# Layer-norm statistics computed in two parts in the embed, mix-out and attention phases

A Trainium2 kernel in raw Bass, reviewed for correctness before it was run.

## The reference

~~~python
import numpy as np
import jax
import jax.numpy as jnp
def _softmax(x, axis=-1):
    return jax.nn.softmax(x, axis=axis)
def _gelu(x):
    return jax.nn.gelu(x, approximate=True)
def _silu(x):
    return jax.nn.silu(x)
def _sigmoid(x):
    return jax.nn.sigmoid(x)
def _layernorm(x, axis=-1, eps=1e-05):
    m = jnp.mean(x, axis=axis, keepdims=True)
    v = jnp.var(x, axis=axis, keepdims=True)
    return (x - m) / jnp.sqrt(v + eps)
def _scatter_add(tgt, idx, src, axis=0):
    return tgt.at[idx].add(src)
def _segment_sum(src, seg, n):
    return jax.ops.segment_sum(src, seg, n)
kernel_name = 'mk_early_fusion_d1_tok_img768_r4_7585da'
def setup_inputs(seed: int=0):
    np.random.seed(seed)
    _w = jnp.asarray
    def _rec_inputs():
        import jax
        import jax.numpy as jnp
        _rk = jax.random.key(seed)
        x = -0.000222058 + 0.999998 * jax.random.normal(jax.random.fold_in(_rk, 1), (8, 3, 96, 96), jnp.float32)
        txt = -5.78238e-05 + 0.554219 * jax.random.normal(jax.random.fold_in(_rk, 2), (8, 512, 192), jnp.float32)
        return (x, txt)
    x, txt = _rec_inputs()
    def _L0_tok_setup():
        import jax, jax.numpy as jnp
        import numpy as np
        from jax import lax
        N_BITS = 4
        PATCH = 16
        def _hilbert_points(p):
            n = 1 << p
            pts = np.zeros((n * n, 2), dtype=np.int32)
            for d in range(n * n):
                t, x, y, s = (d, 0, 0, 1)
                while s < n:
                    rx = 1 & t // 2
                    ry = 1 & (t ^ rx)
                    if ry == 0:
                        if rx == 1:
                            x = s - 1 - x
                            y = s - 1 - y
                        x, y = (y, x)
                    x += s * rx
                    y += s * ry
                    t //= 4
                    s *= 2
                pts[d, 0] = x
                pts[d, 1] = y
            return pts
        _INDEX_MAP = _hilbert_points(N_BITS)
        key = jax.random.key(seed)
        k1, k2 = jax.random.split(key)
        x = jax.random.normal(k1, (128, 3, 64, 64), dtype=jnp.float32)
        W = jax.random.normal(k2, (192, 3, PATCH, PATCH), dtype=jnp.float32) * 0.02
        b = jnp.zeros((192,), dtype=jnp.float32)
        return {'x': x, 'W': W, 'b': b}
    _L0_tok_all = _L0_tok_setup()
    _L0_tok_in = {k: v for k, v in _L0_tok_all.items() if k in ('W', 'b')}
    del _L0_tok_all
    def _L0_attn_setup():
        import jax, jax.numpy as jnp
        import numpy as np
        def depthwise_conv1d(x, w, pad):
            return jax.lax.conv_general_dilated(x, w, window_strides=(1,), padding=[(pad, pad)], dimension_numbers=('NCH', 'OIH', 'NCH'), feature_group_count=x.shape[1])
        key = jax.random.key(seed)
        ks = jax.random.split(key, 6)
        B, L, D, F = (2, 512, 192, 64)
        return {'x': jax.random.normal(ks[0], (B, L, D), jnp.float32), 'w_in': jax.random.normal(ks[1], (D, 4 * D), jnp.float32) * D ** (-0.5), 'b_in': jnp.zeros((4 * D,), jnp.float32), 'w_filt': jax.random.normal(ks[2], (F, D), jnp.float32) * F ** (-0.5), 'b_filt': jnp.zeros((D,), jnp.float32), 'w_short': jax.random.normal(ks[3], (D, 1, 3), jnp.float32) * 0.5, 'b_short': jnp.zeros((D,), jnp.float32), 'w_out': jax.random.normal(ks[4], (D, D), jnp.float32) * D ** (-0.5), 'b_out': jnp.zeros((D,), jnp.float32)}
    _L0_attn_all = _L0_attn_setup()
    _L0_attn_in = {k: v for k, v in _L0_attn_all.items() if k in ('w_in', 'b_in', 'w_filt', 'b_filt', 'w_short', 'b_short', 'w_out', 'b_out')}
    del _L0_attn_all
    def _L0_ffn_setup():
        import jax, jax.numpy as jnp
        import numpy as np
        DIM = 192
        HEADS = 12
        HIDDEN = 768
        E = 8
        TOPK = 2
        EPS = 1e-05
        def _ln(x, g, b):
            m = x.mean(-1, keepdims=True)
            v = jnp.mean((x - m) ** 2, axis=-1, keepdims=True)
            return (x - m) * jax.lax.rsqrt(v + EPS) * g + b
        key = jax.random.key(seed)
        ks = jax.random.split(key, 10)
        s = 0.02
        return {'x': jax.random.normal(ks[0], (8, 256, DIM), jnp.float32), 'ln1_g': jnp.ones((DIM,), jnp.float32), 'ln1_b': jnp.zeros((DIM,), jnp.float32), 'qkv_w': jax.random.normal(ks[1], (DIM, 3 * DIM), jnp.float32) * s, 'proj_w': jax.random.normal(ks[2], (DIM, DIM), jnp.float32) * s, 'proj_b': jnp.zeros((DIM,), jnp.float32), 'ln2_g': jnp.ones((DIM,), jnp.float32), 'ln2_b': jnp.zeros((DIM,), jnp.float32), 'gate_w': jax.random.normal(ks[3], (DIM, E), jnp.float32) * s, 'gate_b': jnp.zeros((E,), jnp.float32), 'w1': jax.random.normal(ks[4], (E, DIM, HIDDEN), jnp.float32) * s, 'b1': jnp.zeros((E, HIDDEN), jnp.float32), 'w2': jax.random.normal(ks[5], (E, HIDDEN, DIM), jnp.float32) * s, 'b2': jnp.zeros((E, DIM), jnp.float32)}
    _L0_ffn_all = _L0_ffn_setup()
    _L0_ffn_in = {k: v for k, v in _L0_ffn_all.items() if k in ('ln1_g', 'ln1_b', 'qkv_w', 'proj_w', 'proj_b', 'ln2_g', 'ln2_b', 'gate_w', 'gate_b', 'w1', 'b1', 'w2', 'b2')}
    del _L0_ffn_all
    return {'x': x, 'txt': txt, 'L0_tok_W': _L0_tok_in['W'], 'L0_tok_b': _L0_tok_in['b'], 'L0_attn_w_in': _L0_attn_in['w_in'], 'L0_attn_b_in': _L0_attn_in['b_in'], 'L0_attn_w_filt': _L0_attn_in['w_filt'], 'L0_attn_b_filt': _L0_attn_in['b_filt'], 'L0_attn_w_short': _L0_attn_in['w_short'], 'L0_attn_b_short': _L0_attn_in['b_short'], 'L0_attn_w_out': _L0_attn_in['w_out'], 'L0_attn_b_out': _L0_attn_in['b_out'], 'L0_ffn_ln1_g': _L0_ffn_in['ln1_g'], 'L0_ffn_ln1_b': _L0_ffn_in['ln1_b'], 'L0_ffn_qkv_w': _L0_ffn_in['qkv_w'], 'L0_ffn_proj_w': _L0_ffn_in['proj_w'], 'L0_ffn_proj_b': _L0_ffn_in['proj_b'], 'L0_ffn_ln2_g': _L0_ffn_in['ln2_g'], 'L0_ffn_ln2_b': _L0_ffn_in['ln2_b'], 'L0_ffn_gate_w': _L0_ffn_in['gate_w'], 'L0_ffn_gate_b': _L0_ffn_in['gate_b'], 'L0_ffn_w1': _L0_ffn_in['w1'], 'L0_ffn_b1': _L0_ffn_in['b1'], 'L0_ffn_w2': _L0_ffn_in['w2'], 'L0_ffn_b2': _L0_ffn_in['b2']}
def reference(x, txt, L0_tok_W, L0_tok_b, L0_attn_w_in, L0_attn_b_in, L0_attn_w_filt, L0_attn_b_filt, L0_attn_w_short, L0_attn_b_short, L0_attn_w_out, L0_attn_b_out, L0_ffn_ln1_g, L0_ffn_ln1_b, L0_ffn_qkv_w, L0_ffn_proj_w, L0_ffn_proj_b, L0_ffn_ln2_g, L0_ffn_ln2_b, L0_ffn_gate_w, L0_ffn_gate_b, L0_ffn_w1, L0_ffn_b1, L0_ffn_w2, L0_ffn_b2):
    import jax
    import jax.numpy as jnp
    def _L0_tok_ref(x, W, b):
        import jax, jax.numpy as jnp
        import numpy as np
        from jax import lax
        N_BITS = 4
        PATCH = 16
        def _hilbert_points(p):
            n = 1 << p
            pts = np.zeros((n * n, 2), dtype=np.int32)
            for d in range(n * n):
                t, x, y, s = (d, 0, 0, 1)
                while s < n:
                    rx = 1 & t // 2
                    ry = 1 & (t ^ rx)
                    if ry == 0:
                        if rx == 1:
                            x = s - 1 - x
                            y = s - 1 - y
                        x, y = (y, x)
                    x += s * rx
                    y += s * ry
                    t //= 4
                    s *= 2
                pts[d, 0] = x
                pts[d, 1] = y
            return pts
        _INDEX_MAP = _hilbert_points(N_BITS)
        y = lax.conv_general_dilated(x, W, window_strides=(PATCH, PATCH), padding='VALID', dimension_numbers=('NCHW', 'OIHW', 'NCHW'))
        y = y + b[None, :, None, None]
        ix = jnp.asarray(_INDEX_MAP[:, 0])
        iy = jnp.asarray(_INDEX_MAP[:, 1])
        flat = y[:, :, ix, iy]
        return jnp.transpose(flat, (0, 2, 1))
    def _L0_attn_ref(x, w_in, b_in, w_filt, b_filt, w_short, b_short, w_out, b_out):
        import jax, jax.numpy as jnp
        import numpy as np
        def depthwise_conv1d(x, w, pad):
            return jax.lax.conv_general_dilated(x, w, window_strides=(1,), padding=[(pad, pad)], dimension_numbers=('NCH', 'OIH', 'NCH'), feature_group_count=x.shape[1])
        B, L, D = x.shape
        F = w_filt.shape[0]
        x_short = depthwise_conv1d(x.transpose(0, 2, 1), w_short, 1).transpose(0, 2, 1) + b_short
        proj = x @ w_in + b_in
        x_proj, z_proj, v1, v2 = jnp.split(proj, 4, axis=-1)
        z = jax.nn.silu(z_proj)
        t = jnp.arange(L, dtype=jnp.float32)[:, None]
        f = jnp.arange(F, dtype=jnp.float32)[None, :]
        pos_basis = jnp.sin(t * f / F)
        filt = (pos_basis @ w_filt + b_filt).T
        conv = depthwise_conv1d(x_proj.transpose(0, 2, 1), filt[:, None, :], L // 2)[:, :, :L]
        y = conv.transpose(0, 2, 1) * v1 * v2 * z
        return (y + x_short) @ w_out + b_out
    def _L0_ffn_ref(x, ln1_g, ln1_b, qkv_w, proj_w, proj_b, ln2_g, ln2_b, gate_w, gate_b, w1, b1, w2, b2):
        import jax, jax.numpy as jnp
        import numpy as np
        DIM = 192
        HEADS = 12
        HIDDEN = 768
        E = 8
        TOPK = 2
        EPS = 1e-05
        def _ln(x, g, b):
            m = x.mean(-1, keepdims=True)
            v = jnp.mean((x - m) ** 2, axis=-1, keepdims=True)
            return (x - m) * jax.lax.rsqrt(v + EPS) * g + b
        B, S, D = x.shape
        hd = D // HEADS
        h = _ln(x, ln1_g, ln1_b)
        qkv = (h @ qkv_w).reshape(B, S, 3, HEADS, hd).transpose(2, 0, 3, 1, 4)
        q, k, v = (qkv[0], qkv[1], qkv[2])
        att = jax.nn.softmax(jnp.einsum('bhqd,bhkd->bhqk', q, k) * hd ** (-0.5), axis=-1)
        o = jnp.einsum('bhqk,bhkd->bhqd', att, v).transpose(0, 2, 1, 3).reshape(B, S, D)
        x = x + o @ proj_w + proj_b
        h2 = _ln(x, ln2_g, ln2_b).reshape(B * S, D)
        logits = h2 @ gate_w + gate_b
        wts, sel = jax.lax.top_k(logits, TOPK)
        wts = jax.nn.softmax(wts.astype(jnp.float32), axis=-1).astype(x.dtype)
        cw = (jax.nn.one_hot(sel, E, dtype=x.dtype) * wts[..., None]).sum(axis=1)
        res = jnp.zeros_like(h2)
        for e in range(E):
            he = jax.nn.gelu(h2 @ w1[e] + b1[e], approximate=False)
            res = res + cw[:, e:e + 1] * (he @ w2[e] + b2[e])
        return x + res.reshape(B, S, D)
    h = _L0_tok_ref(x, L0_tok_W, L0_tok_b)
    h = jnp.concatenate([h, txt], axis=1)
    h = h + _L0_attn_ref(_layernorm(h, axis=-1), L0_attn_w_in, L0_attn_b_in, L0_attn_w_filt, L0_attn_b_filt, L0_attn_w_short, L0_attn_b_short, L0_attn_w_out, L0_attn_b_out)
    h = h + _L0_ffn_ref(_layernorm(h, axis=-1), L0_ffn_ln1_g, L0_ffn_ln1_b, L0_ffn_qkv_w, L0_ffn_proj_w, L0_ffn_proj_b, L0_ffn_ln2_g, L0_ffn_ln2_b, L0_ffn_gate_w, L0_ffn_gate_b, L0_ffn_w1, L0_ffn_b1, L0_ffn_w2, L0_ffn_b2)
    return h
_drawn_inputs = setup_inputs
def setup_inputs(seed=0):
    import zlib
    import numpy as np
    out = dict(_drawn_inputs(seed))
    spreads = {'L0_tok_b': (0.0, 0.1),
     'L0_attn_b_in': (0.0, 0.1),
     'L0_attn_b_filt': (0.0, 0.1),
     'L0_attn_b_short': (0.0, 0.8),
     'L0_attn_b_out': (0.0, 0.8),
     'L0_ffn_ln1_g': (1.0, 0.6),
     'L0_ffn_ln1_b': (0.0, 0.8),
     'L0_ffn_proj_b': (0.0, 0.8),
     'L0_ffn_ln2_g': (1.0, 0.6),
     'L0_ffn_ln2_b': (0.0, 0.8),
     'L0_ffn_gate_b': (0.0, 0.8),
     'L0_ffn_b1': (0.0, 0.8),
     'L0_ffn_b2': (0.0, 0.8)}
    factors = {'L0_ffn_qkv_w': 8.0,
     'L0_ffn_proj_w': 8.0,
     'L0_ffn_gate_w': 8.0,
     'L0_ffn_w1': 8.0,
     'L0_ffn_w2': 8.0}
    for name, (base, spread) in spreads.items():
        noise = np.random.default_rng([zlib.crc32(name.encode()), seed]).standard_normal(out[name].shape)
        drawn = base * np.exp(spread * noise) if base else spread * noise
        out[name] = jnp.asarray(drawn.astype(out[name].dtype))
    for name, factor in factors.items():
        out[name] = (out[name] * factor).astype(out[name].dtype)
    return out
~~~

## The kernel before

This version passed the check below.

Parts that the change does not touch are left out, as marked.

~~~python
from contextlib import ExitStack
import numpy as np
import concourse.bass as bass
from concourse import mybir
F32 = mybir.dt.float32
BF16 = mybir.dt.bfloat16
U32 = mybir.dt.uint32
I32 = mybir.dt.int32
ALU = mybir.AluOpType
ACT = mybir.ActivationFunctionType
AX = mybir.AxisListType
P = 128
B, C, IMG, PATCH, D = 8, 3, 96, 16, 192
GRID = IMG // PATCH
NPATCH = GRID * GRID
N_IMG, N_TXT = 256, 512
S = N_IMG + N_TXT
TB = S // P
NT = B * TB
T_IMG = N_IMG // P
KPATCH = C * PATCH * PATCH
KP = KPATCH // P
HALF = D // 2
FREQ = 64
EPS = 1e-5
CH = 16
NCHUNK = D // CH
TG = 4
TROW = 384
HB = TB // 2
HEADS, HD = 12, 16
GH = 4
NG = HEADS // GH
QH = S // 2
SPLIT = 6 * HD
AUG = 3
KROWS = SPLIT + AUG
VW = HD + 1
E, TOPK, HID = 8, 2, 768
KH = HID // P
NSLOT = NT * TOPK + E
SPARE = 2 * E * P
# ... lines 43 to 59 left out
def shape_tables():
# ... lines 61 to 86 left out
    }
def col(n, width):
    return bass.ds(n * width, width)
class Core:
    def __init__(self, nc, a, out, ctx):
        self.nc, self.a, self.out, self.ctx = nc, a, out, ctx
        def sb(name, shape, dt=F32):
            return ctx.enter_context(nc.sbuf_tensor(name, shape, dt))
# ... lines 95 to 105 left out
        self.ps = ctx.enter_context(nc.psum_tensor("ps", [P, 8, 512], F32))
        self.filt_dram = nc.dram_tensor("filt_rows", (D, TROW), F32, kind="Internal").ap()
        self.slot_x = nc.dram_tensor("slot_x", ((E * NT + 2 * E) * P, D + 1), F32, kind="Internal").ap()
        self.tok_y = nc.dram_tensor("tok_y", (TOPK * NT * P + SPARE, D), F32, kind="Internal").ap()
        self.weight = sb("expert_weight", [P, TOPK, NT])
        self.b2 = sb("expert_b2", [P, E, D])
        self.tile_expert = sb("tile_expert", [P, NSLOT], I32)
        self.tile_at = sb("tile_at", [P, NSLOT], I32)
        self.W1 = self.XS[0:HALF + 1, :].rearrange("p (e c n) -> p e c n", e=E, c=2)
        self.W2 = self.GY[:, :].rearrange("p (e j n) -> p e j n", e=E, j=KH)
def rsqrt_on_pool(nc, pool, core, var_set, step, rstd_set):
    pool.wait_ge(var_set, 1)
    nc.gpsimd.tensor_scalar(core.rstd[:, :], core.var[:, :], EPS, None, ALU.add).then_inc(step, 1)
    pool.wait_ge(step, 1)
    nc.gpsimd.tensor_tensor(core.rstd[:, :], core.rstd[:, :], core.powers[:, :], ALU.pow).then_inc(rstd_set, 1)
def all_stats(nc, dve, core, src, st_set):
    with dve.Fori(0, B) as b:
        for i in range(TB):
            n = b * TB + i
            nc.vector.bn_stats(core.stats[:, col(n, 6)], src[:, col(n, D)]).then_inc(st_set, 1)
def mean_and_var(nc, dve, core, st_set, step, var_set):
    st = core.stats[:, :].rearrange("p (n k) -> p n k", k=6)
    even, odd, sq_even, sq_odd = st[:, :, 1], st[:, :, 4], st[:, :, 2], st[:, :, 5]
    dve.wait_ge(st_set, NT)
    nc.vector.tensor_tensor(core.mean[:, :], even, odd, ALU.add).then_inc(step, 1)
    nc.vector.tensor_tensor(core.dif[:, :], even, odd, ALU.subtract).then_inc(step, 1)
    nc.vector.tensor_tensor(core.var[:, :], sq_even, sq_odd, ALU.add).then_inc(step, 1)
    dve.wait_ge(step, 3)
    nc.vector.tensor_scalar(core.mean[:, :], core.mean[:, :], 0.5, None, ALU.mult).then_inc(step, 1)
    nc.vector.scalar_tensor_tensor(core.dif[:, :], core.dif[:, :], 0.25, core.dif[:, :], ALU.mult, ALU.mult).then_inc(step, 1)
    dve.wait_ge(step, 5)
    nc.vector.scalar_tensor_tensor(core.var[:, :], core.var[:, :], 1.0 / D, core.dif[:, :], ALU.mult, ALU.add).then_inc(var_set, 1)
def embed_phase(core):
    nc, a, H, ps = core.nc, core.a, core.H, core.ps
    with ExitStack() as ctx:
        def sb(name, shape, dt=F32):
            return ctx.enter_context(nc.sbuf_tensor(name, shape, dt))
        def sem(name):
            return ctx.enter_context(nc.semaphore(name))
        patches = sb("patches", [P, KP * B * NPATCH])
        wtok = sb("wtok", [P, KP * D])
# ... lines 147 to 149 left out
        basis = sb("basis", [FREQ + 1, 2 * P - 1])
        wfilt = sb("wfilt_bias", [FREQ + 1, D])
        rows = sb("filter_rows", [HALF, 2, TROW])
        filt_in, tok_in, pick_in, txt_in = sem("e_filt_in"), sem("e_tok_in"), sem("e_pick_in"), sem("e_txt_in")
        filt_mm, rows_set, rows_zero, rows_out = sem("e_filt_mm"), sem("e_rows_set"), sem("e_rows_zero"), sem("e_rows_out")
        emb_mm, emb_set, tok_mm, tok_set = sem("e_emb_mm"), sem("e_emb_set"), sem("e_tok_mm"), sem("e_tok_set")
        st_set, dve_step, var_set, pool_step, rstd_set = sem("e_st_set"), sem("e_dve_step"), sem("e_var_set"), sem("e_pool_step"), sem("e_rstd_set")
        powers_set = sem("e_powers_set")
        h_tiles = H[:, :].rearrange("p (b i c) -> p b i c", b=B, i=TB)
        with nc.Block() as block:
            @block.sync
            def _(sp):
                sp.dma_start(wfilt[0:FREQ, :], a["w_filt"]).then_inc(filt_in, 16)
                sp.dma_start(wfilt[FREQ:FREQ + 1, :], a["b_filt"].rearrange("(a c) -> a c", a=1)).then_inc(filt_in, 16)
                sp.dma_start(basis[:, :], a["basis"]).then_inc(filt_in, 16)
                sp.dma_start(wtok[:, :], a["wtok"]).then_inc(tok_in, 16)
                sp.dma_start(patches[:, :], a["patches"]).then_inc(tok_in, 16)
                sp.dma_start(tokb[:, :], a["tok_b"].rearrange("(a c) -> a c", a=1).broadcast_to((2 * NPATCH, D))).then_inc(tok_in, 16)
                sp.dma_start(pick[:, :], a["pick"]).then_inc(pick_in, 16)
                sp.wait_ge(rows_out, 16)
            @block.scalar
            def _(act):
                act.dma_start(core.ident[:, :], a["ident"]).then_inc(pick_in, 16)
                for b in range(B):
                    act.dma_start(h_tiles[:, b, T_IMG:TB, :], a["txt"][b].rearrange("(i p) c -> p i c", p=P)).then_inc(txt_in, 16)
                act.wait_ge(rows_set, 2)
                act.dma_start(core.filt_dram.rearrange("(h c) t -> c h t", h=2), rows[:, :, :]).then_inc(rows_out, 16)
            @block.gpsimd
            def _(pool):
                nc.gpsimd.memset(rows[:, :, :], 0.0).then_inc(rows_zero, 1)
                nc.gpsimd.memset(core.powers[:, :], -0.5).then_inc(powers_set, 1)
                pool.wait_ge(powers_set, 1)
                rsqrt_on_pool(nc, pool, core, var_set, pool_step, rstd_set)
                pool.wait_ge(rstd_set, 1)
            @block.tensor
            def _(pe):
                pe.wait_ge(filt_in, 48)
                for h in range(2):
                    nc.tensor.matmul(ps[0:HALF, h, 0:2 * P - 1], wfilt[:, h * HALF:(h + 1) * HALF], basis[:, :],
                                     start=True, stop=True).then_inc(filt_mm, 1)
                pe.wait_ge(tok_in, 48)
                for m in range(4):
                    for k in range(KP):
                        off = k * B * NPATCH + m * 2 * NPATCH
                        last = nc.tensor.matmul(ps[0:2 * NPATCH, 2 + m % 2, 0:D], patches[:, off:off + 2 * NPATCH],
                                                wtok[:, k * D:(k + 1) * D], start=(k == 0), stop=(k == KP - 1))
                    last.then_inc(emb_mm, 1)
                    if m >= 1:
                        pe.wait_ge(emb_set, m)
# ... lines 199 to 201 left out
                    b, i = t // T_IMG, t % T_IMG
                    m, r = b // 2, b % 2
                    if t >= 4:
                        pe.wait_ge(tok_set, t - 3)
                    off = (r * T_IMG + i) * P
                    nc.tensor.matmul(ps[:, 4 + t % 4, 0:D], pick[:, off:off + P], emb[:, m * D:(m + 1) * D],
                                     start=True, stop=True).then_inc(tok_mm, 1)
            @block.vector
            def _(dve):
                dve.wait_ge(rows_zero, 1)
                for h in range(2):
                    dve.wait_ge(filt_mm, h + 1)
                    nc.vector.tensor_copy(rows[:, h, 0:P - 1], ps[0:HALF, h, 0:P - 1])
                    nc.vector.tensor_copy(rows[:, h, 2 * P - 1:3 * P - 1], ps[0:HALF, h, P - 1:2 * P - 1]).then_inc(rows_set, 1)
                for m in range(4):
                    dve.wait_ge(emb_mm, m + 1)
                    nc.vector.tensor_tensor(emb[:, m * D:(m + 1) * D], ps[0:2 * NPATCH, 2 + m % 2, 0:D], tokb[:, :],
                                            ALU.add).then_inc(emb_set, 1)
                for t in range(B * T_IMG):
                    b, i = t // T_IMG, t % T_IMG
                    dve.wait_ge(tok_mm, t + 1)
                    nc.vector.tensor_copy(h_tiles[:, b, i, :], ps[:, 4 + t % 4, 0:D]).then_inc(tok_set, 1)
                dve.wait_ge(tok_set, B * T_IMG)
                dve.wait_ge(txt_in, 16 * B)
                all_stats(nc, dve, core, H, st_set)
                mean_and_var(nc, dve, core, st_set, dve_step, var_set)
def project_phase(core):
    nc, a, H, ps = core.nc, core.a, core.H, core.ps
    with ExitStack() as ctx:
        def sb(name, shape, dt=F32):
            return ctx.enter_context(nc.sbuf_tensor(name, shape, dt))
        def sem(name):
            return ctx.enter_context(nc.semaphore(name))
        w_in = sb("w_in", [HALF + 1, 2, 4 * D])
        hn = sb("hn", [P, 2, D])
# ... lines 237 to 243 left out
        XS = core.XS[0:HALF, :].rearrange("p (c t) -> p c t", c=2)
        with nc.Block() as block:
# ... lines 246 to 251 left out
            def _(pool):
                nc.gpsimd.memset(hnT[0:HALF, :, :, 0:1], 0.0).then_inc(edges, 1)
                nc.gpsimd.memset(hnT[0:HALF, :, :, S + 1:S + 2], 0.0).then_inc(edges, 1)
            @block.vector
            def _(dve):
                def norm(n, u):
                    nc.vector.tensor_scalar(hn[:, u, :], H[:, col(n, D)], core.mean[:, bass.ds(n, 1)],
                                            core.rstd[:, bass.ds(n, 1)], ALU.subtract, ALU.mult).then_inc(hn_set, 1)
                def gate(n, u):
                    dve.wait_ge(sz_set, n + 1)
                    nc.vector.tensor_tensor(szv[:, u, :], sz[:, u, :], ps[:, 2 + u, D:2 * D], ALU.mult).then_inc(szv_set, 1)
                    dve.wait_ge(szv_set, n + 1)
                    nc.vector.tensor_tensor(core.GY[:, col(n, D)], szv[:, u, :], ps[:, 4 + u, 0:D], ALU.mult).then_inc(g_set, 1)
                def short_conv(b, w, k):
                    tap, c = k // 2, k % 2
# ... lines 267 to 270 left out
                    else:
                        dve.wait_ge(xs_step, b * 6 + k)
                        nc.vector.scalar_tensor_tensor(out, hnT[0:HALF, w, c, tap:tap + S], wsh[:, c, tap:tap + 1], out,
                                                       ALU.mult, ALU.add).then_inc(xs_step, 1)
                def batch(b, w, first, last):
                    for i in range(TB):
                        n, u = b * TB + i, i % 2
# ... lines 278 to 302 left out
            def _(pe):
                def transpose(n, u):
                    pe.wait_ge(hn_set, n + 1)
                    for c in range(2):
                        last = nc.tensor.transpose(ps[0:HALF, u, c * P:(c + 1) * P], hn[:, u, c * HALF:(c + 1) * HALF], core.ident[:, :])
                    last.then_inc(t_ready, 1)
                def batch(b, w, last):
                    for i in range(TB):
                        n, u = b * TB + i, i % 2
# ... lines 312 to 342 left out
def conv_phase(core):
    nc, a, ps = core.nc, core.a, core.ps
    with ExitStack() as ctx:
        def sb(name, shape, dt=F32):
            return ctx.enter_context(nc.sbuf_tensor(name, shape, dt))
        def sem(name):
            return ctx.enter_context(nc.semaphore(name))
# ... lines 350 to 363 left out
        CHAINS = [(0, (0, 1, 2), 0), (1, (5, 4, 3), 5), (0, (3,), 1), (1, (2,), 4), (0, (4,), 2), (1, (1,), 3)]
        with nc.Block() as block:
# ... lines 366 to 379 left out
            def _(pool):
                nc.gpsimd.memset(xc[:, :, :, :], 0.0).then_inc(xc_zero, 1)
                pool.wait_ge(xc_zero, 1)
                with pool.Fori(0, NCHUNK) as q:
                    pool.wait_ge(toep_free, q * TG + TG)
                    for half in range(2):
                        src = x4[:, :, HB * (1 - half):HB * (2 - half), bass.ds(q * CH, CH)].rearrange("p b i c -> p c i b")
                        dst = xc[:, :, half, 0:HB * B].rearrange("p c (i b) -> p c i b", i=HB)
                        nc.gpsimd.tensor_copy(dst, src).then_inc(xc_set, 1)
            @block.tensor
            def _(pe):
# ... lines 391 to 435 left out
            def _(act):
                act.sem_inc(edge_set, 2)
                with act.Fori(0, NCHUNK) as q:
                    act.wait_ge(toep_free, q * TG + 2 * TG)
                    for half in range(2):
                        act.wait_ge(y_free, q * 2 + (half + 1))
                        src = ps[:, 2 + half, :].rearrange("p (g t) -> p g t", g=TG)[:, :, ::-1]
                        nc.scalar.activation(edge[:, half, :, :], src, ACT.Copy).then_inc(edge_set, 1)
            @block.vector
            def _(dve):
                dve.sem_inc(y_free, 2)
                dve.wait_ge(tab_in, 80)
                with dve.Fori(0, NCHUNK) as q:
                    for k, (bank, _, out) in enumerate(CHAINS):
# ... lines 450 to 452 left out
                        w = wf[:, bass.ds(q * CH, CH)].rearrange("p (a c) -> p a c", a=1).broadcast_to((P, B, CH))
                        nc.vector.tensor_tensor(dst, src, w, ALU.mult).then_inc(zw_set, 1)
                    for half in range(2):
                        dve.wait_ge(y_ready, q * 2 + (half + 1))
                        src = ps[:, 4 + half, :].rearrange("p (c k) -> p c k", k=32)[:, :, 0:HB * B]
                        src = src.rearrange("p c (i b) -> p b i c", i=HB)
                        y = g4[:, :, half * HB:(half + 1) * HB, bass.ds(q * CH, CH)]
                        nc.vector.tensor_tensor(y, src, y, ALU.mult).then_inc(y_free, 1)
def mix_out_phase(core):
    nc, a, H, ps = core.nc, core.a, core.H, core.ps
    with ExitStack() as ctx:
        def sb(name, shape, dt=F32):
            return ctx.enter_context(nc.sbuf_tensor(name, shape, dt))
        def sem(name):
            return ctx.enter_context(nc.semaphore(name))
# ... lines 468 to 476 left out
        XS = core.XS[0:HALF, :].rearrange("p (c t) -> p c t", c=2)
        NP = NT // 2
        with nc.Block() as block:
            @block.sync
            def _(sp):
                sp.dma_start(w_out[0:HALF, :, :], a["w_out"].rearrange("(c k) n -> k c n", c=2)).then_inc(w_ready, 16)
                sp.dma_start(w_out[HALF:HALF + 1, 1, :], a["b_out"].rearrange("(a c) -> a c", a=1)).then_inc(w_ready, 16)
            @block.gpsimd
            def _(pool):
                nc.gpsimd.memset(sT[HALF:HALF + 1, :, :, :], 1.0).then_inc(ones, 1)
                pool.wait_ge(ones, 1)
                with pool.Fori(0, B) as b:
                    pool.wait_ge(var_set, b + 1)
                    nc.gpsimd.tensor_tensor(rstd[:, :], var[:, :], core.powers[:, 0:TB], ALU.pow).then_inc(rstd_set, 1)
                rsqrt_on_pool(nc, pool, core, var2_set, pool_step2, rstd2_set)
                pool.wait_ge(rstd2_set, 1)
            @block.scalar
            def _(act):
                for u in range(2):
                    nc.scalar.activation(yt[:, u, :], core.GY[:, col(u, D)], ACT.Copy).then_inc(yt_set, 1)
                with act.Fori(1, NP) as i:
                    for u in range(2):
                        act.wait_ge(t_ready, i * 2 + (u - 1))
                        nc.scalar.activation(yt[:, u, :], core.GY[:, col(i * 2 + u, D)], ACT.Copy).then_inc(yt_set, 1)
            @block.tensor
            def _(pe):
                def transpose(n, u):
# ... lines 504 to 506 left out
                    mm.then_inc(t_ready, 1)
                def pair(i, last):
                    for u in range(2):
                        n = i * 2 + u
# ... lines 511 to 523 left out
            def _(dve):
                dve.sem_inc(h_set, 2)
                def add_short(n, u):
                    dve.wait_ge(t_ready, n + 1)
                    nc.vector.tensor_tensor(sT[0:HALF, u, :, :], ps[0:HALF, u, 0:2 * P].rearrange("p (c t) -> p c t", c=2),
                                            XS[:, :, col(n, P)], ALU.add).then_inc(sT_set, 1)
                def resid(n, u):
                    dve.wait_ge(o_ready, n + 1)
                    dve.wait_ge(h_set, n + 2)
                    nc.vector.tensor_tensor(H[:, col(n, D)], ps[:, 2 + u, 0:D], H[:, col(n, D)], ALU.add).then_inc(h_set, 1)
                def stat_h(n, i):
                    nc.vector.bn_stats(stats[:, i, :], H[:, col(n, D)]).then_inc(st_set, 1)
                def moments(b):
                    def then(k, op):
                        op.then_inc(dve_step, 1)
                        if k in (3, 5, 6):
                            dve.wait_ge(dve_step, b * 6 + k)
                    even, odd, sq_even, sq_odd = stats[:, :, 1], stats[:, :, 4], stats[:, :, 2], stats[:, :, 5]
                    dve.wait_ge(st_set, b * TB + TB)
                    then(1, nc.vector.tensor_tensor(mean[:, :], even, odd, ALU.add))
                    then(2, nc.vector.tensor_tensor(dif[:, :], even, odd, ALU.subtract))
# ... lines 545 to 547 left out
                    then(6, nc.vector.scalar_tensor_tensor(var[:, :], var[:, :], 1.0 / D, dif[:, :], ALU.mult, ALU.add))
                    nc.vector.tensor_scalar(var[:, :], var[:, :], EPS, None, ALU.add).then_inc(var_set, 1)
                def norm_h(b, i):
                    if i == 0:
                        dve.wait_ge(rstd_set, b + 1)
                    n = b * TB + i
                    nc.vector.tensor_scalar(core.XA[:, col(n, D)], H[:, col(n, D)], mean[:, i:i + 1], rstd[:, i:i + 1],
                                            ALU.subtract, ALU.mult).then_inc(x_set, 1)
                def stat_x(b, i):
                    n = b * TB + i
                    dve.wait_ge(x_set, n + 1)
                    nc.vector.bn_stats(core.stats[:, col(n, 6)], core.XA[:, col(n, D)]).then_inc(st2_set, 1)
                NORM = {2: (0,), 3: (1, 2), 4: (3, 4), 5: (5,)}
                MEASURE = {3: (0,), 4: (1, 2), 5: (3, 4)}
                def batch(b, before, last):
                    for i in range(TB):
                        n = b * TB + i
                        if not (last and i == TB - 1):
                            add_short(n + 1, (i + 1) % 2)
                        resid(n, i % 2)
                        if i > 0:
                            stat_h(n - 1, i - 1)
                        elif before > 0:
                            stat_h(n - 1, TB - 1)
                            if before > 1:
                                stat_x(b - 2, TB - 1)
                            moments(b - 1)
                        if before > 0:
                            for k in NORM.get(i, ()):
                                norm_h(b - 1, k)
                            for k in MEASURE.get(i, ()):
                                stat_x(b - 1, k)
                add_short(0, 0)
                batch(0, 0, False)
                batch(1, 1, False)
                with dve.Fori(2, B - 1) as b:
                    batch(b, 2, False)
                batch(B - 1, 2, True)
                dve.wait_ge(h_set, NT + 2)
                stat_h(NT - 1, TB - 1)
                stat_x(B - 2, TB - 1)
                moments(B - 1)
                for i in range(TB):
                    norm_h(B - 1, i)
                for i in range(TB):
                    stat_x(B - 1, i)
                mean_and_var(nc, dve, core, st2_set, dve_step2, var2_set)
def attention_phase(core):
    nc, a, ps = core.nc, core.a, core.ps
    X = core.XA
    with ExitStack() as ctx:
        def sb(name, shape, dt=F32):
            return ctx.enter_context(nc.sbuf_tensor(name, shape, dt))
        def sem(name):
            return ctx.enter_context(nc.semaphore("a_" + name))
        QS = core.XS[0:KROWS, 0:HEADS * S // 2].bitcast(BF16).rearrange("p (h t) -> p h t", h=HEADS)
        KS = core.XS[0:KROWS, HEADS * S // 2:HEADS * S].bitcast(BF16).rearrange("p (h t) -> p h t", h=HEADS)
        PT2 = core.XS[:, HEADS * S:NT * P * 2].rearrange("p (u h t) -> p u h t", u=2, h=GH)
        V = core.GY[:, 0:TB * HEADS * 32].rearrange("p (i h c) -> p i h c", i=TB, h=HEADS)
        at = TB * HEADS * 32
        VN = core.GY[:, at:at + TB * D].rearrange("p (i c) -> p i c", i=TB)
        at += TB * D
        PT = [PT2[:, 0], PT2[:, 1], core.GY[:, at:at + GH * QH].rearrange("p (h t) -> p h t", h=GH)]
# ... lines 611 to 617 left out
        R = sb("qk_rest", [P, 3, S])
# ... lines 619 to 624 left out
        O = sb("attn_out", [P, TB, D])
        oT = sb("attn_outT", [HALF + 1, 2, 2, P])
        qk_dram = nc.dram_tensor("qk_parts", (3, 2 * D, S), BF16, kind="Internal").ap()
# ... lines 628 to 635 left out
        MICRO = 2 * TB
        M_ALL = NG * MICRO
        UNITS = GH * TB * 2
        MAXIMA = UNITS + 1
        AHEAD = 16
        SB, XB = 3, 2
        JOBS = TB + 1 + 6
        PREP_AT = 1
        MIDDLE = {PREP_AT + TB + 4 + 2 * t: t for t in range(3)}
        B6 = {1: "o21"} | {2 + j: f"tail{j}" for j in range(TB + 1)} | {
            9: "m1", 10: "o00", 13: "o01", 19: "o10", 20: "m2", 25: "o11", 31: "o20", 32: "m0"}
        ORDER = list(B6.values())
        LATE = TB + 2
# ... lines 649 to 657 left out
        with nc.Block() as block:
            @block.sync
            def _(sp):
# ... lines 661 to 668 left out
                def load(g):
                    hs = slice(g * GH, (g + 1) * GH)
                    row = 0
                    for part, times in ((0, 3), (1, 2), (2, 1)):
                        for _ in range(times):
                            src = qk_dram[part, g * GH * HD:(g + 1) * GH * HD, :].rearrange("(h r) t -> r h t", h=GH)
                            sp.dma_start(QS[row:row + HD, hs, :], src).then_inc(qk_in[g], 16)
                            row += HD
                    row = 0
                    for n in (3, 2, 1):
                        for part in range(n):
                            src = qk_dram[part, D + g * GH * HD:D + (g + 1) * GH * HD, :].rearrange("(h r) t -> r h t", h=GH)
                            sp.dma_start(KS[row:row + HD, hs, :], src).then_inc(qk_in[g], 16)
                            row += HD
                def maxima_in(b, g):
# ... lines 684 to 716 left out
            def _(pool):
                nc.gpsimd.memset(KS[SPLIT:KROWS, :, :], 1.0).then_inc(const_set, 1)
                pool.wait_ge(const_set, 1)
                nc.gpsimd.memset(V[:, :, :, HD:HD + 1], 1.0).then_inc(const_set, 1)
                nc.gpsimd.memset(V[:, :, :, HD + 1:32], 0.0).then_inc(const_set, 1)
                pool.wait_ge(const_set, 3)
                nc.gpsimd.memset(oT[HALF:HALF + 1, :, :, :], 1.0).then_inc(const_set, 1)
                def low_parts(nb):
                    for t in range(3):
                        pool.wait_ge(m_part, nb * 3 + (t + 1))
                        nc.gpsimd.tensor_tensor(parts[:, t, 2, :], R[:, t, :], parts[:, t, 1, :], ALU.subtract).then_inc(l_set, 1)
                def place_values(nb, before):
                    pool.wait_ge(v_set, nb * TB + TB)
# ... lines 730 to 733 left out
                            pool.wait_ge(pv_done, before * M_ALL + ((g + 1) * MICRO + 3))
                        nc.gpsimd.tensor_tensor(V[:, :, hs, 0:HD], VN[:, :, g * GH * HD:(g + 1) * GH * HD].rearrange("p i (h c) -> p i h c", h=GH),
                                                ones, ALU.mult).then_inc(v_full, 1)
                pool.wait_ge(const_set, 4)
                low_parts(0)
                place_values(0, None)
                with pool.Fori(0, B - 1) as b:
                    low_parts(b + 1)
                    place_values(b + 1, b)
                rsqrt_on_pool(nc, pool, core, var_set, pool_step, rstd_set)
                pool.wait_ge(rstd_set, 1)
            @block.tensor
            def _(pe):
                def prep_job(nb, j, banks=1):
                    bank = prep_bank(j, banks)
                    if j <= TB + 1 and j + 2 - banks > 0:
                        pe.wait_ge(prep_free, nb * (TB + 1) + (j + 2 - banks))
                    if j == 0:
                        pe.wait_ge(r_set, nb * 6 + 1)
                    if j > TB + 1:
# ... lines 754 to 799 left out
                def bank6_job(b, what):
# ... lines 801 to 821 left out
                    mm.then_inc(b6_ready, 1)
                def batch(b, first, last):
                    for M in range(M_ALL):
                        mb, t = ahead(b, M)
# ... lines 826 to 914 left out
            def _(dve):
                def norm(nb, i):
# ... lines 917 to 919 left out
                    nc.vector.tensor_scalar(xn[:, i % 2, :], X[:, col(n, D)], core.mean[:, bass.ds(n, 1)],
                                            core.rstd[:, bass.ds(n, 1)], ALU.subtract, ALU.mult).then_inc(xn_set, 1)
                def rest(nb, j, banks=1):
                    k = j - TB - 1
                    t, half = k // 2, slice(k % 2 * QH, (k % 2 + 1) * QH)
                    dve.wait_ge(h_part, nb * 6 + (k + 1))
                    if k == 0 and not (isinstance(nb, int) and nb == 0):
                        dve.wait_ge(l_set, nb * 3)
                    nc.vector.tensor_tensor(R[:, t, half], ps[:, prep_bank(j, banks), 0:QH], parts[:, t, 0, half], ALU.subtract).then_inc(r_set, 1)
                def maximum(b, t, q):
                    g, k = t // MICRO, t % MICRO * GH + q
# ... lines 931 to 939 left out
                def read_bank6(b, what):
                    dve.wait_ge(b6_ready, b6(b, what) + 1)
                    if what[0] == "m":
                        g = int(what[1])
                        at = ((b + 1 if g == 0 else b) * NG + g) * 4
                        p = nm_parts[:, g, :, :]
                        nc.vector.tensor_scalar(nm[:, 0, :], ps[0:GH * TB, 6, 0:P], -1.0, None, ALU.mult).then_inc(b6_free, 1)
                        dve.wait_ge(b6_free, b6(b, what) + 2)
                        nc.vector.tensor_copy(p[:, 0, :], nm[:, 0, :]).then_inc(nm_step, 1)
                        dve.wait_ge(nm_step, at + 1)
                        nc.vector.tensor_tensor(nm[:, 1, :], nm[:, 0, :], p[:, 0, :], ALU.subtract).then_inc(nm_step, 1)
                        dve.wait_ge(nm_step, at + 2)
                        nc.vector.tensor_copy(p[:, 1, :], nm[:, 1, :]).then_inc(nm_step, 1)
                        dve.wait_ge(nm_step, at + 3)
                        nc.vector.tensor_tensor(p[:, 2, :], nm[:, 1, :], p[:, 1, :], ALU.subtract).then_inc(nm_step, 1)
                        dve.wait_ge(nm_step, at + 4)
                        dve.sem_inc(nm_set, 1)
                    elif what[0] == "o":
                        g, half = int(what[1]), int(what[2])
                        ob = b - 1 if what == "o21" else b
                        src = ps[:, 6, 0:QH].rearrange("p (i h c) -> p i h c", i=HB, h=GH)
                        nc.vector.reciprocal(rc[:, :, :], src[:, :, :, HD]).then_inc(rc_set, 1)
                        dve.wait_ge(rc_set, ob * (2 * NG) + (2 * g + half + 1))
                        dst = O[:, half * HB:(half + 1) * HB, g * GH * HD:(g + 1) * GH * HD].rearrange("p i (h c) -> p i h c", h=GH)
                        scale = rc[:, :, :].rearrange("p i (h a) -> p i h a", a=1).broadcast_to((P, HB, GH, HD))
                        nc.vector.tensor_tensor(dst, src[:, :, :, 0:HD], scale, ALU.mult).then_inc(b6_free, 1)
                    else:
                        j = int(what[4])
# ... lines 968 to 973 left out
                def stat(b, i):
                    n = b * TB + (i - TB)
                    dve.wait_ge(b6_free, b6(b, f"tail{TB}") + 2)
                    nc.vector.bn_stats(core.stats[:, col(n, 6)], X[:, col(n, D)]).then_inc(st_set, 1)
                def batch(b, first, last):
                    for M in range(M_ALL):
                        mb, t = ahead(b, M)
# ... lines 981 to 984 left out
                            norm(b + 1, M - PREP_AT + 1)
                        if more:
                            maxima(mb, t, 1)
                        if M in B6 and not (first and M < 2 + TB + 1) and not (last and B6[M] == "m0"):
                            read_bank6(b, B6[M])
                        if not first and 11 <= M < 11 + TB:
                            stat(b, M - 11)
                        if not last and TB < M - PREP_AT < JOBS:
                            rest(b + 1, M - PREP_AT)
                dve.sem_inc(mx_set, SB)
                dve.sem_inc(b6_free, 1)
                dve.sem_inc(r_set, 1)
                dve.wait_ge(w_in, 64)
                for i in range(TB):
                    norm(0, i)
                for j in range(TB + 1, JOBS):
                    rest(0, j, 2)
                for t in range(AHEAD):
                    maxima(0, t, 0)
                    maxima(0, t, 1)
                    if t == MICRO:
                        read_bank6(-1, "m0")
                batch(0, True, False)
                with dve.Fori(1, B - 1) as b:
                    batch(b, False, False)
                batch(B - 1, False, True)
                for what in ORDER[:LATE]:
                    read_bank6(B, what)
                for i in range(TB):
                    stat(B, i)
                mean_and_var(nc, dve, core, st_set, dve_step, var_set)
def route_phase(core):
    nc, a, ps = core.nc, core.a, core.ps
    X = core.XA
    with ExitStack() as ctx:
        def sb(name, shape, dt=F32):
            return ctx.enter_context(nc.sbuf_tensor(name, shape, dt))
        def sem(name):
            return ctx.enter_context(nc.semaphore(name))
        RT = NT // 4
# ... lines 1025 to 1056 left out
        with nc.Block() as block:
# ... lines 1058 to 1078 left out
            def _(pool):
                nc.gpsimd.memset(hT[HALF:HALF + 1, :, :, :], 1.0).then_inc(const_set, 1)
                pool.wait_ge(const_set, 1)
                nc.gpsimd.memset(ones[:, :], 1.0).then_inc(const_set, 1)
                for b in range(B):
                    cols = slice(b * TB * D, (b + 1) * TB * D)
                    nc.gpsimd.tensor_tensor(core.H[:, cols], core.H[:, cols], X[:, cols], ALU.add).then_inc(hx_set, 1)
                pool.wait_ge(hx_set, B)
                nc.gpsimd.memset(empty[:, :, :], 0.0).then_inc(zero_set, 1)
                pool.wait_ge(zero_set, 1)
                pool.wait_ge(const_in, 128)
                nc.gpsimd.tensor_copy(empty[:, :, D], spare[:, 0, :]).then_inc(spare_set, 1)
                pool.wait_ge(empty_out, 16)
                nc.gpsimd.tensor_copy(empty[:, :, D], spare[:, 1, :]).then_inc(spare_set, 1)
                pool.wait_ge(spare_set, 2)
                with pool.Fori(0, NT // 4) as i:
                    for u in range(4):
                        pool.wait_ge(send_set, i * 4 + (u + 1))
                        pool.sem_inc(sending, 1)
                        for k in range(TOPK):
                            pool.indirect_dma_start(core.slot_x, bass.IndirectOffsetOnAxis(ap=send_at[:, u, k:k + 1], axis=0),
                                                    send[:, u, k, :], None).then_inc(sent[u], 16)
                pool.wait_ge(fill_set, 1)
                for e in range(E):
                    pool.indirect_dma_start(core.slot_x, bass.IndirectOffsetOnAxis(ap=fill_at[:, e:e + 1], axis=0),
                                            empty[:, e, :], None).then_inc(filled, 16)
                for u in range(4):
                    pool.wait_ge(sent[u], TOPK * 16 * (NT // 4))
                pool.wait_ge(filled, 16 * E)
            @block.tensor
            def _(pe):
# ... lines 1110 to 1115 left out
                def gate(n, u):
                    pe.wait_ge(hT_set, n + 3)
                    nc.tensor.matmul(ps[:, 2, col(n, E)], hT[0:HALF, u, 0, :], gate_w[0:HALF, 0, :], start=True, stop=False)
                    nc.tensor.matmul(ps[:, 2, col(n, E)], hT[:, u, 1, :], gate_w[:, 1, :], start=False, stop=True).then_inc(g_ready, 1)
                pe.wait_ge(const_in, 128)
                pe.wait_ge(const_set, 2)
# ... lines 1122 to 1267 left out
def expert_phase(core):
    nc, a, ps = core.nc, core.a, core.ps
    with ExitStack() as ctx:
        def sb(name, shape, dt=F32):
            return ctx.enter_context(nc.sbuf_tensor(name, shape, dt))
        def sem(name):
            return ctx.enter_context(nc.semaphore(name))
        U = 8
# ... lines 1276 to 1408 left out
def combine_phase(core):
    nc, H = core.nc, core.H
    with ExitStack() as ctx:
        def sb(name, shape, dt=F32):
            return ctx.enter_context(nc.sbuf_tensor(name, shape, dt))
        def sem(name):
            return ctx.enter_context(nc.semaphore(name))
        U = 4
# ... lines 1417 to 1448 left out
PHASES = (embed_phase, project_phase, conv_phase, mix_out_phase, attention_phase, route_phase, expert_phase,
# ... lines 1450 to 1455 left out
_OUT = ((B, S, D), "float32")
# ... lines 1457 to 1474 left out
def kernel(**inputs):
# ... lines 1476 to 1479 left out
    a = {k: nc.dram_tensor("in_" + k, v.shape, mybir.dt.from_np(v.dtype), kind="ExternalInput").ap() for k, v in arrays.items()}
    out = nc.dram_tensor("out_0_dram", _OUT[0], F32, kind="ExternalOutput").ap()
# ... lines 1482 to 1487 left out
~~~

## The change

The mean, variance and reciprocal standard deviation of all 48 token tiles used to be computed in one piece at the end of three phases. The change gives `mean_and_var` and `rsqrt_on_pool` a tile selector and a part number, so that each phase handles the tiles that are ready early and leaves only a small remainder for its tail. The embed phase does the text tiles while the patch matmuls run. The mix-out phase does the first six batches, and the attention phase the first seven, inside the last batch.

~~~diff
--- before.py
+++ after.py
@@ -112,30 +112,29 @@
         self.tile_expert = sb("tile_expert", [P, NSLOT], I32)
         self.tile_at = sb("tile_at", [P, NSLOT], I32)
         self.W1 = self.XS[0:HALF + 1, :].rearrange("p (e c n) -> p e c n", e=E, c=2)
         self.W2 = self.GY[:, :].rearrange("p (e j n) -> p e j n", e=E, j=KH)
-def rsqrt_on_pool(nc, pool, core, var_set, step, rstd_set):
-    pool.wait_ge(var_set, 1)
-    nc.gpsimd.tensor_scalar(core.rstd[:, :], core.var[:, :], EPS, None, ALU.add).then_inc(step, 1)
-    pool.wait_ge(step, 1)
-    nc.gpsimd.tensor_tensor(core.rstd[:, :], core.rstd[:, :], core.powers[:, :], ALU.pow).then_inc(rstd_set, 1)
-def all_stats(nc, dve, core, src, st_set):
-    with dve.Fori(0, B) as b:
-        for i in range(TB):
-            n = b * TB + i
-            nc.vector.bn_stats(core.stats[:, col(n, 6)], src[:, col(n, D)]).then_inc(st_set, 1)
-def mean_and_var(nc, dve, core, st_set, step, var_set):
+def rsqrt_on_pool(nc, pool, core, var_set, step, rstd_set, tiles, part):
+    var, rstd, minus_half = tiles(core.var[:, :]), tiles(core.rstd[:, :]), tiles(core.powers[:, :])
+    pool.wait_ge(var_set, part + 1)
+    nc.gpsimd.tensor_scalar(rstd, var, EPS, None, ALU.add).then_inc(step, 1)
+    pool.wait_ge(step, part + 1)
+    nc.gpsimd.tensor_tensor(rstd, rstd, minus_half, ALU.pow).then_inc(rstd_set, 1)
+def mean_and_var(nc, dve, core, st_set, count, step, var_set, tiles, part):
     st = core.stats[:, :].rearrange("p (n k) -> p n k", k=6)
-    even, odd, sq_even, sq_odd = st[:, :, 1], st[:, :, 4], st[:, :, 2], st[:, :, 5]
-    dve.wait_ge(st_set, NT)
-    nc.vector.tensor_tensor(core.mean[:, :], even, odd, ALU.add).then_inc(step, 1)
-    nc.vector.tensor_tensor(core.dif[:, :], even, odd, ALU.subtract).then_inc(step, 1)
-    nc.vector.tensor_tensor(core.var[:, :], sq_even, sq_odd, ALU.add).then_inc(step, 1)
-    dve.wait_ge(step, 3)
-    nc.vector.tensor_scalar(core.mean[:, :], core.mean[:, :], 0.5, None, ALU.mult).then_inc(step, 1)
-    nc.vector.scalar_tensor_tensor(core.dif[:, :], core.dif[:, :], 0.25, core.dif[:, :], ALU.mult, ALU.mult).then_inc(step, 1)
-    dve.wait_ge(step, 5)
-    nc.vector.scalar_tensor_tensor(core.var[:, :], core.var[:, :], 1.0 / D, core.dif[:, :], ALU.mult, ALU.add).then_inc(var_set, 1)
+    even, odd, sq_even, sq_odd = (tiles(st[:, :, k]) for k in (1, 4, 2, 5))
+    mean, dif, var = tiles(core.mean[:, :]), tiles(core.dif[:, :]), tiles(core.var[:, :])
+    dve.wait_ge(st_set, count)
+    nc.vector.tensor_tensor(mean, even, odd, ALU.add).then_inc(step, 1)
+    nc.vector.tensor_tensor(dif, even, odd, ALU.subtract).then_inc(step, 1)
+    nc.vector.tensor_tensor(var, sq_even, sq_odd, ALU.add).then_inc(step, 1)
+    dve.wait_ge(step, part * 5 + 3)
+    nc.vector.tensor_scalar(mean, mean, 0.5, None, ALU.mult).then_inc(step, 1)
+    nc.vector.scalar_tensor_tensor(dif, dif, 0.25, dif, ALU.mult, ALU.mult).then_inc(step, 1)
+    dve.wait_ge(step, part * 5 + 5)
+    nc.vector.scalar_tensor_tensor(var, var, 1.0 / D, dif, ALU.mult, ALU.add).then_inc(var_set, 1)
+def between(first, end):
+    return lambda ap: ap[:, first:end]
 def embed_phase(core):
     nc, a, H, ps = core.nc, core.a, core.H, core.ps
     with ExitStack() as ctx:
         def sb(name, shape, dt=F32):
@@ -155,8 +154,12 @@
         emb_mm, emb_set, tok_mm, tok_set = sem("e_emb_mm"), sem("e_emb_set"), sem("e_tok_mm"), sem("e_tok_set")
         st_set, dve_step, var_set, pool_step, rstd_set = sem("e_st_set"), sem("e_dve_step"), sem("e_var_set"), sem("e_pool_step"), sem("e_rstd_set")
         powers_set = sem("e_powers_set")
         h_tiles = H[:, :].rearrange("p (b i c) -> p b i c", b=B, i=TB)
+        def image(ap):
+            return ap.rearrange("p (b i) -> p b i", b=B)[:, :, 0:T_IMG]
+        def text(ap):
+            return ap.rearrange("p (b i) -> p b i", b=B)[:, :, T_IMG:TB]
         with nc.Block() as block:
             @block.sync
             def _(sp):
                 sp.dma_start(wfilt[0:FREQ, :], a["w_filt"]).then_inc(filt_in, 16)
@@ -178,10 +181,11 @@
             def _(pool):
                 nc.gpsimd.memset(rows[:, :, :], 0.0).then_inc(rows_zero, 1)
                 nc.gpsimd.memset(core.powers[:, :], -0.5).then_inc(powers_set, 1)
                 pool.wait_ge(powers_set, 1)
-                rsqrt_on_pool(nc, pool, core, var_set, pool_step, rstd_set)
-                pool.wait_ge(rstd_set, 1)
+                rsqrt_on_pool(nc, pool, core, var_set, pool_step, rstd_set, text, 0)
+                rsqrt_on_pool(nc, pool, core, var_set, pool_step, rstd_set, image, 1)
+                pool.wait_ge(rstd_set, 2)
             @block.tensor
             def _(pe):
                 pe.wait_ge(filt_in, 48)
                 for h in range(2):
@@ -207,13 +211,21 @@
                     nc.tensor.matmul(ps[:, 4 + t % 4, 0:D], pick[:, off:off + P], emb[:, m * D:(m + 1) * D],
                                      start=True, stop=True).then_inc(tok_mm, 1)
             @block.vector
             def _(dve):
+                def statistics(first, end):
+                    with dve.Fori(0, B) as b:
+                        for i in range(first, end):
+                            n = b * TB + i
+                            nc.vector.bn_stats(core.stats[:, col(n, 6)], H[:, col(n, D)]).then_inc(st_set, 1)
                 dve.wait_ge(rows_zero, 1)
                 for h in range(2):
                     dve.wait_ge(filt_mm, h + 1)
                     nc.vector.tensor_copy(rows[:, h, 0:P - 1], ps[0:HALF, h, 0:P - 1])
                     nc.vector.tensor_copy(rows[:, h, 2 * P - 1:3 * P - 1], ps[0:HALF, h, P - 1:2 * P - 1]).then_inc(rows_set, 1)
+                dve.wait_ge(txt_in, 16 * B)
+                statistics(T_IMG, TB)
+                mean_and_var(nc, dve, core, st_set, B * (TB - T_IMG), dve_step, var_set, text, 0)
                 for m in range(4):
                     dve.wait_ge(emb_mm, m + 1)
                     nc.vector.tensor_tensor(emb[:, m * D:(m + 1) * D], ps[0:2 * NPATCH, 2 + m % 2, 0:D], tokb[:, :],
                                             ALU.add).then_inc(emb_set, 1)
@@ -221,11 +233,10 @@
                     b, i = t // T_IMG, t % T_IMG
                     dve.wait_ge(tok_mm, t + 1)
                     nc.vector.tensor_copy(h_tiles[:, b, i, :], ps[:, 4 + t % 4, 0:D]).then_inc(tok_set, 1)
                 dve.wait_ge(tok_set, B * T_IMG)
-                dve.wait_ge(txt_in, 16 * B)
-                all_stats(nc, dve, core, H, st_set)
-                mean_and_var(nc, dve, core, st_set, dve_step, var_set)
+                statistics(0, T_IMG)
+                mean_and_var(nc, dve, core, st_set, NT, dve_step, var_set, image, 1)
 def project_phase(core):
     nc, a, H, ps = core.nc, core.a, core.H, core.ps
     with ExitStack() as ctx:
         def sb(name, shape, dt=F32):
@@ -484,13 +495,16 @@
             @block.gpsimd
             def _(pool):
                 nc.gpsimd.memset(sT[HALF:HALF + 1, :, :, :], 1.0).then_inc(ones, 1)
                 pool.wait_ge(ones, 1)
-                with pool.Fori(0, B) as b:
+                with pool.Fori(0, B - 1) as b:
                     pool.wait_ge(var_set, b + 1)
                     nc.gpsimd.tensor_tensor(rstd[:, :], var[:, :], core.powers[:, 0:TB], ALU.pow).then_inc(rstd_set, 1)
-                rsqrt_on_pool(nc, pool, core, var2_set, pool_step2, rstd2_set)
-                pool.wait_ge(rstd2_set, 1)
+                rsqrt_on_pool(nc, pool, core, var2_set, pool_step2, rstd2_set, between(0, NT - 2 * TB), 0)
+                pool.wait_ge(var_set, B)
+                nc.gpsimd.tensor_tensor(rstd[:, :], var[:, :], core.powers[:, 0:TB], ALU.pow).then_inc(rstd_set, 1)
+                rsqrt_on_pool(nc, pool, core, var2_set, pool_step2, rstd2_set, between(NT - 2 * TB, NT), 1)
+                pool.wait_ge(rstd2_set, 2)
             @block.scalar
             def _(act):
                 for u in range(2):
                     nc.scalar.activation(yt[:, u, :], core.GY[:, col(u, D)], ACT.Copy).then_inc(yt_set, 1)
@@ -571,8 +585,10 @@
                             stat_h(n - 1, TB - 1)
                             if before > 1:
                                 stat_x(b - 2, TB - 1)
                             moments(b - 1)
+                            if last:
+                                mean_and_var(nc, dve, core, st2_set, NT - 2 * TB, dve_step2, var2_set, between(0, NT - 2 * TB), 0)
                         if before > 0:
                             for k in NORM.get(i, ()):
                                 norm_h(b - 1, k)
                             for k in MEASURE.get(i, ()):
@@ -590,9 +606,9 @@
                 for i in range(TB):
                     norm_h(B - 1, i)
                 for i in range(TB):
                     stat_x(B - 1, i)
-                mean_and_var(nc, dve, core, st2_set, dve_step2, var2_set)
+                mean_and_var(nc, dve, core, st2_set, NT, dve_step2, var2_set, between(NT - 2 * TB, NT), 1)
 def attention_phase(core):
     nc, a, ps = core.nc, core.a, core.ps
     X = core.XA
     with ExitStack() as ctx:
@@ -739,10 +755,11 @@
                 place_values(0, None)
                 with pool.Fori(0, B - 1) as b:
                     low_parts(b + 1)
                     place_values(b + 1, b)
-                rsqrt_on_pool(nc, pool, core, var_set, pool_step, rstd_set)
-                pool.wait_ge(rstd_set, 1)
+                rsqrt_on_pool(nc, pool, core, var_set, pool_step, rstd_set, between(0, NT - TB), 0)
+                rsqrt_on_pool(nc, pool, core, var_set, pool_step, rstd_set, between(NT - TB, NT), 1)
+                pool.wait_ge(rstd_set, 2)
             @block.tensor
             def _(pe):
                 def prep_job(nb, j, banks=1):
                     bank = prep_bank(j, banks)
@@ -990,8 +1007,10 @@
                         if not first and 11 <= M < 11 + TB:
                             stat(b, M - 11)
                         if not last and TB < M - PREP_AT < JOBS:
                             rest(b + 1, M - PREP_AT)
+                        if last and M == 11 + TB:
+                            mean_and_var(nc, dve, core, st_set, NT - TB, dve_step, var_set, between(0, NT - TB), 0)
                 dve.sem_inc(mx_set, SB)
                 dve.sem_inc(b6_free, 1)
                 dve.sem_inc(r_set, 1)
                 dve.wait_ge(w_in, 64)
@@ -1011,9 +1030,9 @@
                 for what in ORDER[:LATE]:
                     read_bank6(B, what)
                 for i in range(TB):
                     stat(B, i)
-                mean_and_var(nc, dve, core, st_set, dve_step, var_set)
+                mean_and_var(nc, dve, core, st_set, NT, dve_step, var_set, between(NT - TB, NT), 1)
 def route_phase(core):
     nc, a, ps = core.nc, core.a, core.ps
     X = core.XA
     with ExitStack() as ctx:
~~~

## The check

The check is the build for the chip, then a run in the instruction-level simulator with its race detector on. The run must end, and the outputs must be finite and agree with the reference within bounds. The ways it can end:

A. it passes
B. a data race: two accesses to the same memory (SBUF, PSUM or DRAM) that nothing orders, a PSUM bank conflict among them
C. a semaphore race: a wait that different increments can meet, or an increment or clear that is not ordered with a wait and can change what the wait sees
D. deadlock or hang: instructions wait on each other for ever, whether the build finds the cycle, the simulator stops, or the run times out
E. NaN or inf turns up in an output or on the way
F. wrong values: finite, but they differ from the reference by more than the check allows
G. a read of memory that was never written or still holds another tile's data, or an access out of bounds
H. the build refuses the kernel: no space, an operand or instruction that the hardware rules do not allow, or a check of the builder such as low-precision accumulation
I. the chip stops the program with an error

## The review, before the run

**Step counts in the helpers.** `mean_and_var` increments `step` five times per part and waits for `part * 5 + 3` and `part * 5 + 5`, so 3, 5, 8, 10. `rsqrt_on_pool` increments its own `step` once per part and waits for `part + 1`. `var_set` and `rstd_set` rise by one per part, and all three Pool tails now wait for 2. Each in-place read inside a part is still behind a wait.

**Embed, counts.** `statistics(T_IMG, TB)` issues 8 × 4 = 32 increments of `st_set`, matching `B * (TB - T_IMG)`. The image pass adds 16 and reaches `NT` = 48. Text tiles are read after `dve.wait_ge(txt_in, 16 * B)`, which covers all eight loads. Image tiles are read after `tok_set` reaches 16. The text DMAs wait for nothing on DVE, so placing that wait before the embedding copies closes no cycle.

**Embed, regions.** `text` and `image` split each group of six into columns 2..5 and 0..1, so all 48 columns are written. Pool reads the text columns of `core.var` while DVE may be writing the image columns, and nothing orders the two. The bytes are disjoint but interleaved. A detector that compared bounding ranges would object. The version that passed already has Pool filling one head group of `V` under a wait on that group's progress while PE can still read other groups. Those regions interleave over `i` in the same way, so strided regions appear to be resolved.

**Embed, operand shapes.** `st[:, :, k]` is a step-6 view, and splitting it gives two free dimensions with steps 36 and 6. `tensor_tensor` already takes three free dimensions in this kernel. `scalar_tensor_tensor` with two free dimensions is not seen in the visible code. This is the least trusted place, though two is modest.

**Mix-out, counts.** The first part runs in `batch(B - 1, 2, True)` at `i == 0`, after `stat_x(b - 2, TB - 1)`.
- `MEASURE` has covered tiles 0..4 of batches 0..5 in trips 1..6, which is 30.
- `stat_x(b - 2, TB - 1)` has covered tile 5 of batches 0..5 in trips 2..7, which is 6.
- The total is 36 = `NT - 2 * TB`, exactly the tiles of `between(0, 36)`.
- The remaining 12 are 5 of batch 6 in the last trip, then its sixth, then 6 of batch 7.

**Mix-out, Pool order.** The loop takes `var_set` 1..7, and the seventh comes from `moments(B - 2)` just before the first part. Pool then waits for `var2_set` 1, which DVE reaches without needing Pool. Next come `var_set` 8 and the pow that releases `norm_h(B - 1)`, then `var2_set` 2. DVE issues these in the same order, so neither side blocks the other. Local `var` and `rstd` keep their old handshake.

**Attention, counts.** `stat(b, i)` measures batch `b - 1` at M = 11..16, skipping the first batch. At M = 17 of the last batch, batches 0..6 are done: 42 = `NT - TB`. M = 17 lies inside `M_ALL` = 36. The six `stat(B, i)` calls complete 48.

**Attention, overwriting live data.** `norm` reads `core.mean` and `core.rstd` in this phase. The first part overwrites columns 0..41, whose reads ended when batch 6 was prepared during batch 5. Batch 7 uses columns 42..47, was normalised during batch 6, and is not touched by the first part. Pool's write to `rstd` follows `var_set`, which is later than those reads through the PE handshakes. Pool reaches the first part only after its last `place_values`, and DVE never waits on that result.

**Other items.** The second part touches disjoint columns of `mean`, `dif`, `var` and `rstd`. The visible call sites of both helpers use the new signature, and the visible use of `all_stats` is gone. `core.powers` is set before use and sliced by the same selector. The arithmetic per tile is unchanged. PSUM use is unchanged.

Chances: A 0.91, B 0.03, C 0.01, D 0.01, E 0.005, F 0.01, G 0.005, H 0.02, I 0.00.

Forecast: A

## The result

The version passed the check.

## Why

No earlier attempt or run with a part left out is shown. The pass covers the whole change, and the slips below are not run.

**Step thresholds.** `mean_and_var` now runs twice per phase on the same `step` semaphore and adds 5 each time. The waits `part * 5 + 3` and `part * 5 + 5` give 3 and 5, then 8 and 10. With the old constants, the second part would find both waits already met, so the last `scalar_tensor_tensor`, which reads `dif`, could start before the write of `dif` issued just ahead of it had landed. The Trainium skill's VectorE page says the drain between Vector instructions does not make such a read safe.

**Embed, operands and counts.** The text part sits behind `dve.wait_ge(txt_in, 16 * B)`, which counts all eight loads. ACT issues those loads before `act.wait_ge(rows_set, 2)`, and DVE does the row copies before it waits on them, so moving the wait closes no cycle. `statistics(T_IMG, TB)` gives 8 × 4 = 32, the count passed. Passing `NT` there would leave DVE waiting for 16 increments that come later in its own queue.

**Embed, interleaved columns.** Pool may read the text columns of `core.var` while DVE writes the image columns, and no semaphore orders the two. They are safe because `text` takes columns 2 to 5 of each six and `image` takes 0 and 1, so no byte is shared. Had the selectors overlapped by one column, that column would have been an unordered read and write.

**Mix-out, count and place.** The sixth tile of a batch is measured one trip after its other five.
- Trips 1 to 6 give 5 `MEASURE` tiles each, 30 in all.
- Trips 2 to 7 give one `stat_x(b - 2, TB - 1)` each, 6 in all.

The sum is 36, which equals `NT - 2 * TB`. The sixth of those single tiles is issued ahead of the new call, with `moments(b - 1)` between them. In code order, a call placed before that `stat_x` would be the waiter and the `stat_x` the holder, both on DVE: the queue would wait at 35 for its own later instruction.

**Mix-out, Pool order.** The loop now ends at `B - 1`, so Pool serves `var_set` 1 to 7, then `var2_set` 1, then `var_set` 8, then `var2_set` 2. DVE reaches the same points in that order, through `moments(B - 2)`, the first part, `moments(B - 1)` and the second part. The eighth pow is still issued, so `norm_h(B - 1, 0)` gets `rstd_set` 8. Shortening the loop without it would have left DVE waiting for ever.

**Attention.** `stat(b, i)` runs at M = 11 to 16 in every batch but the first, on the previous batch's tiles. By M = 17 of the last batch the count is 7 × 6 = 42, which is `NT - TB`. At M = 15 it would be 41, and the wait would block the instruction due at M = 16. The first part overwrites columns 0 to 41 of `core.mean`. The visible `norm` calls for those batches come earlier in DVE's order, and in the last batch the call would name batch `B`, which does not exist; the guard on it is in lines left out.

**What stays open.** The pass does not tell whether the detector separates interleaved columns by exact bytes in general, only that it accepted this pair. It gives no timing, so the intended gain is not shown. Several lines of these phases are left out, among them the definitions of the local mix-out buffers.

## On a chip

A simulator pass does not show whether the earlier parts shorten the run. The Trainium skill's SBUF page says a Vector instruction with two SBUF inputs and a GpSimd instruction that reads SBUF contend, the second to start waiting until the first ends, and part of Pool's work now falls where DVE may be busy. Nothing shown compares the `ALU.pow` results with silicon, though the change leaves that arithmetic as it was.

## The review in hindsight

The forecast was right. The deciding step was counting increments up to each insertion point: 32 in embed, 36 in mix-out with the late sixth tile included, and 42 in attention. At those places too large a number would have hung DVE on its own queue, and too small a number would have let the sums start before their statistics were written. Following Pool and DVE through the end of mix-out closed the other hang.

The place it trusted least, `scalar_tensor_tensor` on an operand with two free dimensions, was accepted by the build.

One argument was weaker than its wording. "so strided regions appear to be resolved" leans on Pool filling `V` while PE reads other groups, and part of that code, including the PE side, is left out above. The disjoint columns in `text` and `image` prove that no data is shared; how the detector treats interleaved ranges was a guess until the run.

In attention, "through the PE handshakes" also leans on left-out lines, though DVE's own order of `norm` before the first part supports the same conclusion.

## What to carry to other kernels

When a one-shot step is split into parts that share a semaphore, recompute every threshold as the total so far, and count the producers that come before the new call in the same queue, pipelined stragglers included, and check that no other increment can meet the threshold early. When a loop is shortened to fit a new step between its last two trips, check that the last trip is still issued and that both engines meet the waits in the same order. Where two parts run unordered on different engines, list the columns each selector covers and check that they are disjoint; in PSUM disjoint columns of one bank and quadrant still collide.
